# A change to a kernel

A Trainium2 kernel in Tile for eight cores. Each change is traced through the code before it is run; then its result is given, and at the end why.

## The inputs

From the reference program:

~~~python
kernel_name = 'mk_adj_resnorm_d4_adj_r2_ce3f48'
~~~

The reference program's inputs, by name, type and shape, before any split over the cores:

~~~text
x: bfloat16 [5120, 64]
adj: bfloat16 [5120, 5120]
L0_gnn_W_u: bfloat16 [64, 64]
L0_gnn_diag_u: bfloat16 [2048]
L0_gnn_par_u: bfloat16 [2]
L0_gnn_W_i: bfloat16 [64, 64]
L0_gnn_diag_i: bfloat16 [3072]
L0_gnn_par_i: bfloat16 [2]
L0_gnn_ln_gamma: bfloat16 [64]
L0_gnn_ln_beta: bfloat16 [64]
L2_gnn_W: bfloat16 [128, 64]
L2_gnn_b: bfloat16 [64]
L3_gnn_weight: bfloat16 [4, 64, 64]
L3_gnn_bias: bfloat16 [64]
~~~

## The kernel

This version passes the check below.

~~~python
from contextlib import ExitStack
import numpy as np
import ml_dtypes
import concourse.bass as bass
import concourse.tile as tile
from concourse import mybir
from concourse.masks import make_identity
BF = mybir.dt.bfloat16
F32 = mybir.dt.float32
ALU = mybir.AluOpType
ACTF = mybir.ActivationFunctionType
AX = mybir.AxisListType
ENG = mybir.EngineType
P = 128
NR = 8
MC = 5
F = 64
NPAN = 5
GROUPS = [list(range(8))]
LN_EPS = 1e-5
def input_shard_spec():
    c8 = ("core_a", "core_b", "hbm")
    return {"x": (c8, None), "adj": (c8, None)}
def _select_table():
    t = np.zeros((8, 40, 10), np.float32)
    for c in range(8):
        for m in range(5):
            q = c * 5 + m
            t[c, q, m if q < 16 else 5 + m] = 1.0
    return t.astype(ml_dtypes.bfloat16)
HOP = 0.13
PEHOP = 0.2
GATE = (15, 19)
LOADED = 23.06
HB = {0: (0, 0), 1: (1, 0), 2: (1, 1), 3: (2, 0), 4: (3, 0)}
HN = {0: 1, 1: 2, 2: 1, 3: 1}
class Order:
    def __init__(self, rings):
        self.free = {"pe": 0.0, "dve": 0.0, "act": 0.0, "pool": 0.0}
        self.done = {}
        self.waiting = {}
        self.ready = []
        self.count = 0
        self.rings = {tag: (n, []) for tag, n in rings.items()}
        self.wire = 0.0
        self.kind = None
    def add(self, key, eng, fn, deps=(), prio=0.0, at=0.0, slot=None, rel=None):
        deps = [d if isinstance(d, tuple) and len(d) == 2 and isinstance(d[1], float) else (d, None) for d in deps]
        t = dict(key=key, eng=eng, fn=fn, prio=(prio, self.count), at=at, slot=slot, rel=rel, left=0)
        self.count += 1
        for d, lat in deps:
            if d in self.done:
                self._arrive(t, d, lat)
            else:
                t["left"] += 1
                self.waiting.setdefault(d, []).append((t, lat))
        if not t["left"]:
            self.ready.append(t)
    def _arrive(self, t, d, lat):
        when, src = self.done[d]
        if lat is None:
            lat = 0.0 if src == "net" else PEHOP if "pe" in (src, t["eng"][0][0]) and not src == t["eng"][0][0] else HOP
            if src == "pe" and t["eng"][0][0] == "pe":
                lat = 0.0
        t["at"] = max(t["at"], when + lat)
    def _finish(self, key, when, src):
        self.done[key] = (when, src)
        for t, lat in self.waiting.pop(key, ()):
            self._arrive(t, key, lat)
            t["left"] -= 1
            if not t["left"]:
                self.ready.append(t)
    def run(self):
        while self.ready:
            cands = {}
            for t in self.ready:
                at = t["at"]
                if t["slot"]:
                    n, ring = self.rings[t["slot"]]
                    if len(ring) >= n:
                        if ring[-n] not in self.done:
                            continue
                        at = max(at, self.done[ring[-n]][0] + PEHOP)
                for e, dur in t["eng"]:
                    cands.setdefault(e, []).append((max(at, self.free[e]), t["prio"], dur, e, t))
            best = None
            for e, cs in cands.items():
                c = min(cs, key=lambda c: c[:2])
                if e == "pool":
                    c = min((d for d in cs if d[0] <= c[0] + 0.2), key=lambda c: (c[1], c[0]))
                if e in ("dve", "act"):
                    c = min((d for d in cs if d[0] <= c[0] + 0.3 * c[2]), key=lambda c: (c[1], c[0]))
                if best is None or c[:3] < best[:3]:
                    best = c
            start, _, dur, e, t = best
            if e == "pe":
                kind = t["slot"] == "q"
                dur += 0.11 * (kind != self.kind)
                self.kind = kind
                if start - self.free["pe"] > 0.3:
                    self.idle(int((16 if start < 9 else 15) * (start - self.free["pe"])))
            self.ready.remove(t)
            if t["slot"]:
                self.rings[t["slot"]][1].append(t["rel"])
            if len(t["eng"]) > 1:
                t["fn"](e)
            else:
                t["fn"]()
            self.free[e] = start + dur
            if e == "pool":
                go = max(start + 0.38, self.wire, min(LOADED, start + 4.2))
                self.wire = go + 0.364
                self._finish(t["key"], self.wire + 0.32, "net")
            else:
                self._finish(t["key"], start + dur, e)
        assert not self.waiting, list(self.waiting)[:5]
def kernel(tc, ins, outs):
    nc = tc.nc
    x, adj, out = ins["x"], ins["adj"], outs[0]
    table = nc.inline_tensor(_select_table(), name="chunk_select")
    with (
        tc.sbuf_pool(name="big", bufs=1) as big,
        tc.sbuf_pool(name="const", bufs=1) as cst,
        ExitStack() as late_pools,
        tc.manual_schedule(engines={ENG.PE, ENG.DVE, ENG.Activation, ENG.Pool, ENG.SP}),
    ):
        V, S, T = nc.vector, nc.scalar, nc.tensor
        early_pools = ExitStack()
        pacc = early_pools.enter_context(tc.psum_pool(name="pacc", bufs=1))
        ptr = early_pools.enter_context(tc.psum_pool(name="ptr", bufs=1))
        pz = early_pools.enter_context(tc.psum_pool(name="pz", bufs=1))
        pools = {}
        rings = {"tr": 3, "z": 1, "q": 3}
        turns = dict.fromkeys(rings, 0)
        def turn(tag, shape, dt, name):
            turns[tag] += 1
            pool = ptr if tag == "tr" else pz if tag == "z" else late("q")
            return pool.tile(shape, dt, name=name, tag=f"{tag}{turns[tag] % rings[tag]}")
        def late(which):
            if not pools:
                early_pools.close()
                pools["q"] = late_pools.enter_context(tc.psum_pool(name="psmall", bufs=1, reuse_waits="tile"))
                pools["acc"] = late_pools.enter_context(tc.psum_pool(name="pstage", bufs=1, reuse_waits="tile"))
            return pools[which]
        def sb(name, shape, dt=F32):
            return cst.tile(shape, dt, name=name)
        ident = sb("ident", [P, P], BF)
        make_identity(nc, ident[:])
        warm = sb("warm", [P, F], BF)
        V.memset(warm[:], 0.0)
        xb = sb("xb", [P, MC, F], BF)
        nc.sync.dma_start(out=xb[:], in_=x[:, :].rearrange("(m p) f -> p m f", p=P))
        wui = sb("wui", [F, 2, F], BF)
        d40 = sb("d40", [40, P], BF)
        par = sb("par", [P, 4], BF)
        nc.sync.dma_start(out=wui[:, 0, :], in_=ins["L0_gnn_W_u"][:, :])
        nc.gpsimd.dma_start(out=wui[:, 1, :], in_=ins["L0_gnn_W_i"][:, :])
        nc.gpsimd.dma_start(out=d40[0:16, :], in_=ins["L0_gnn_diag_u"][:].rearrange("(q p) -> q p", p=P))
        nc.gpsimd.dma_start(out=d40[16:40, :], in_=ins["L0_gnn_diag_i"][:].rearrange("(q p) -> q p", p=P))
        nc.sync.dma_start(out=par[:, 0:2], in_=ins["L0_gnn_par_u"][:].partition_broadcast(P))
        pid = S.partition_id()
        sel = sb("sel", [40, 10], BF)
        S.dma_start(out=sel[:], in_=table[bass.ds(pid, 1), :, :].rearrange("a q m -> (a q) m"))
        S.dma_start(out=par[:, 2:4], in_=ins["L0_gnn_par_i"][:].partition_broadcast(P))
        S.preload_act_table(ACTF.Sqrt)
        anat = {}
        gam = sb("gam", [P, F + 1], BF)
        vecs = sb("vecs", [P, 3, F], BF)
        for p in range(NPAN):
            for m in range(MC):
                t = big.tile([P, 1024], BF, name=f"an{p}_{m}")
                nc.sync.dma_start(out=t[:], in_=adj[m * P:(m + 1) * P, p * 1024:(p + 1) * 1024])
                anat[p, m] = t
            if p == 1:
                nc.sync.dma_start(out=gam[:, 0:F], in_=ins["L0_gnn_ln_gamma"][:].partition_broadcast(P))
                nc.sync.dma_start(out=vecs[:, 0, :], in_=ins["L0_gnn_ln_beta"][:].partition_broadcast(P))
        V.memset(gam[:, F:F + 1], 1.0)
        bet, b2v, b3v = (vecs[:, i, :] for i in range(3))
        w2 = sb("w2", [F, 2, F], BF)
        w3r = sb("w3r", [F, 4, F], BF)
        def late_loads(after):
            for dst, src in (
                (b2v, ins["L2_gnn_b"][:].partition_broadcast(P)),
                (b3v, ins["L3_gnn_bias"][:].partition_broadcast(P)),
                (w2[:, 0, :], ins["L2_gnn_W"][64:128, :]),
                (w2[:, 1, :], ins["L2_gnn_W"][0:64, :]),
                (w3r[:], ins["L3_gnn_weight"][:, :, :].rearrange("k i o -> i k o")),
            ):
                load = nc.sync.dma_start(out=dst, in_=src)
                tc.add_manual_dep(load.ins, after.ins.name, mybir.DependencyInfo(mybir.DependencyClass.Sync, mybir.DependencyReason.DATA), reason="late load")
        epsc, onec = sb("epsc", [P, 1]), sb("onec", [P, 1])
        V.memset(epsc[:], LN_EPS)
        V.memset(onec[:], 1.0)
        zg = [sb(f"zg{p}", [P, NR, 80], BF) for p in range(NPAN)]
        for t in zg:
            V.memset(t[:, :, 64:65], 1.0)
        zr = [sb(f"zr{p}", [P, NR, F], BF) for p in range(NPAN)]
        rw = sb("rw", [F, 3, F], BF)
        V.tensor_scalar(rw[:, 0, :], ident[0:64, 0:64], -1.0 / 64, None, ALU.add)
        cen = rw[:, 0, :]
        STAGES = ("x1", "y", "b3", "b2", "b1")
        ev = {(s, m): sb(f"ev_{s}{m}", [P, NR, F], BF) for s in STAGES for m in range(MC)}
        ev.update({("o", m): sb(f"ev_o{m}", [P, NR * F], BF) for m in range(MC)})
        shared = [t[:] for t in zg] + [t[:] for t in zr] + [t[:] for t in ev.values()]
        with tc.collective(replica_groups=GROUPS, shared_outs=shared, sems=2 * NPAN + 6 * MC) as cc:
            sems = list(cc.sems)
            od = Order(rings)
            def broadcast(dst, src, **pattern):
                s = sems.pop(0)
                inc = cc.remote_dma_broadcast_einops(dst, src, remote_sem=s, **pattern)
                cc.wait_inc(s, inc, acquire=[dst])
            def gather(key, dst, src, dep, prio):
                od.add(key, [("pool", 0.06)], lambda: broadcast(dst, src, repeat="R p f -> S p R f"), [dep], prio)
            def vec(key, dur, fn, deps, prio, at=0.0):
                od.add(key, [("dve", dur)], fn, deps, prio, at)
            def act(key, dur, fn, deps, prio, at=0.0):
                od.add(key, [("act", dur)], fn, deps, prio, at)
            wps = turn("tr", [F, F], F32, "wps")
            for _ in range(40):
                T.matmul(wps[:], lhsT=warm[:], rhs=warm[:], start=True, stop=True)
            od.free["pe"] = 2.5
            od.free["act"] = 3.5
            wm, pp, dsc = sb("wm", [F, 2]), sb("pp", [P, 2]), sb("dsc", [P, 2, MC])
            xt, e, et = sb("xt", [F, MC, P], BF), sb("e", [P, MC, F], BF), sb("et", [P, MC, F])
            ps = {}
            def emit_xt():
                ps["xt"] = turn("z", [F, MC, P], BF, "xtp")
                for m in range(MC):
                    T.transpose(ps["xt"][:, m, :], xb[:, m, :], ident[:])
            def emit_d():
                ps["d"] = turn("tr", [P, 10], F32, "dps")
                T.matmul(ps["d"][:], lhsT=d40[:], rhs=sel[:], start=True, stop=True)
            def emit_ep(i):
                ms = range(2 * i, min(2 * i + 2, MC))
                def f():
                    if i:
                        t = h_bank(1 + i)[:, 0:len(ms) * 3 * F].rearrange("p (m k f) -> p m k f", m=len(ms), k=3)
                    else:
                        t = turn("z", [P, 2, 3, F], F32, "ep0")
                    for j, m in enumerate(ms):
                        ps["e", m] = t[:, j, :, :]
                        T.matmul(t[:, j, :, :], lhsT=xt[:, m, :], rhs=rw[:], start=(j == 0), stop=(j == len(ms) - 1), skip_group_check=True)
                return f
            od.add("xtT", [("pe", 0.4)], emit_xt, prio=-5, at=2.5, slot="z", rel="xt")
            vec("xt", 0.4, lambda: V.tensor_copy(out=xt[:], in_=ps["xt"][:]), ["xtT"], -6)
            vec("wm", 0.14, lambda: V.tensor_reduce(wm[:], wui[:], AX.X, ALU.add), [], -5, at=3.0)
            vec("wc", 0.2, lambda: V.scalar_tensor_tensor(rw[:, 1:3, :], wm[:].unsqueeze(2).broadcast_to((F, 2, F)), -1.0 / 64, wui[:], ALU.mult, ALU.add), ["wm"], -5)
            vec("pp", 0.07, lambda: V.tensor_tensor(pp[:], par[:, 0:4:2], par[:, 1:4:2], ALU.mult), [], -5, at=4.1)
            for i in range(3):
                last = ("e", min(2 * i + 1, MC - 1))
                od.add(("ep", i), [("pe", 0.2)], emit_ep(i), ["xt", "wc"] + ["d"] * (i > 0), -5, slot=None if i else "z", rel=last)
            ex = sb("ex", [P, MC, F])
            for m in range(MC):
                act(("ex", m), 0.2, lambda m=m: S.copy(out=ex[:, m, :], in_=ps["e", m][:, 0, :]), [("ep", m // 2)], -5)
            od.add("d", [("pe", 0.06)], emit_d, [("ep", 0)], -4.5, at=4.4, slot="tr", rel="dsc1")
            for k in range(2):
                vec(f"dsc{k}", 0.13, lambda k=k: V.tensor_scalar(dsc[:, k, :], ps["d"][:, 5 * k:5 * k + 5], pp[:, k:k + 1], None, ALU.mult), ["d", "pp"], -5)
            for m in range(MC):
                vec(("et", m), 0.2, lambda m=m: V.scalar_tensor_tensor(et[:, m, :], ps["e", m][:, 1, :], dsc[:, 0, m:m + 1], ex[:, m, :], ALU.mult, ALU.add), ["dsc1", ("ex", m)], -4)
                vec(("e", m), 0.2, lambda m=m: V.scalar_tensor_tensor(e[:, m, :], ps["e", m][:, 2, :], dsc[:, 1, m:m + 1], et[:, m, :], ALU.mult, ALU.add), [("et", m)], -4)
            at, acc, seen = {}, {}, {}
            def flags(key, n):
                seen[key] = seen.get(key, 0) + 1
                return dict(start=seen[key] == 1, stop=seen[key] == n, skip_group_check=True)
            def h_bank(b):
                if b not in acc:
                    acc[b] = pacc.tile([P, 512], F32, name=f"acc_h{b}")
                return acc[b]
            def h_acc(o):
                b, j = HB[o]
                return b, h_bank(b)[:, j * 65:j * 65 + 65]
            def accumulator(s, o):
                if (s, o) not in acc:
                    acc[s, o] = late("acc").tile([P, F], F32, name=f"acc_{s}{o}", tag=f"acc{o}")
                return acc[s, o]
            def emit_t(p, m):
                def f():
                    tp = ps["T", p, m] = turn("tr", [P, 8, P], BF, f"tp{p}_{m}")
                    for b in range(8):
                        T.transpose(tp[:, b, :], anat[p, m][:, b * P:(b + 1) * P], ident[:])
                return f
            def emit_at(p, m):
                def f(eng):
                    t = at[p, m] = big.tile([P, 8, P], BF, name=f"at{p}_{m}")
                    if eng == "dve":
                        V.tensor_copy(out=t[:], in_=ps["T", p, m][:])
                    else:
                        S.copy(out=t[:], in_=ps["T", p, m][:])
                return f
            def emit_z(p, m):
                def f():
                    if ("z", p) not in ps:
                        ps["z", p] = turn("z", [P, NR, F], F32, f"zt{p}")
                    for b in range(8):
                        T.matmul(ps["z", p][:, b, :], lhsT=anat[p, m][:, b * P:(b + 1) * P], rhs=e[:, m, :], **flags(("z", p), 40))
                return f
            def emit_h(p, o):
                def f():
                    bank, a = h_acc(o)
                    for b in range(8):
                        T.matmul(a, lhsT=at[p, o][:, b, :], rhs=zg[p][:, b, 0:65], **flags(("h", bank), 40 * HN[bank]))
                return f
            zp, zm, gate = {}, {}, sb("gate", [1, 1], BF)
            for p in range(NPAN):
                for m in range(MC):
                    i = p * MC + m
                    arr = 4.5 + 0.795 * i + 0.2 * (i > 9)
                    od.add(("T", p, m), [("pe", 0.53)], emit_t(p, m), [("ep", 2)], prio=i + 0.5, at=arr, slot="tr", rel=("at", p, m))
                    od.add(("at", p, m), [("dve", 0.6), ("act", 0.9)], emit_at(p, m), [("T", p, m)], prio=i)
                    od.add(("z", p, m), [("pe", 0.265)], emit_z(p, m), [("e", m)], prio=i - 20, at=arr,
                           slot="z" if m == 0 else None, rel=("zp", p))
                    od.add(("h", p, m), [("pe", 0.265)], emit_h(p, m), [("at", p, m), ("zg", p)], prio=100 + m * NPAN + p)
                zp[p], zm[p] = sb(f"zp{p}", [P, NR, F], BF), sb(f"zm{p}", [P, F], BF)
                zdone = [("z", p, m) for m in range(MC)]
                def emit_zp(eng, p=p):
                    (V.tensor_copy if eng == "dve" else S.copy)(out=zp[p][:], in_=ps["z", p][:])
                def emit_zr(p=p):
                    if p < 2:
                        nc.gpsimd.tensor_copy(out=gate[:], in_=anat[GATE[p] // MC, GATE[p] % MC][0:1, 0:1])
                    broadcast(zr[p][:], zp[p][:], rearrange="R p S f -> S p R f")
                od.add(("zp", p), [("act", 0.5), ("dve", 0.6)], emit_zp, zdone, -3)
                od.add(("zr", p), [("pool", 0.06)], emit_zr, [("zp", p)], prio=-50, at=4.5 + 0.795 * (22 if p == 3 else GATE[min(p, 1)]))
                def reduce(p=p):
                    with nc.allow_low_precision("bf16 exchange operand"):
                        r = V.tensor_reduce(zm[p][:], zr[p][:].rearrange("p r f -> p f r"), AX.X, ALU.add)
                    if p == NPAN - 1:
                        late_loads(r)
                vec(("zm", p), 0.62, reduce, [("zr", p)], -3)
                gather(("zg", p), zg[p][:, :, 0:64], zm[p][:], ("zm", p), 0)
            xb2 = sb("xb2", [P, MC, F])
            bm, betc, b3c = sb("bm", [P, 2]), sb("betc", [P, F]), sb("b3c", [P, F])
            w3 = sb("w3", [F, 4, F], BF)
            cw3 = sb("cw3", [F, 4, F], BF)
            def emit_cp():
                ps["cp"] = turn("q", [F, 4, F], F32, "cp")
                T.matmul(ps["cp"][:], lhsT=cen, rhs=w3[:], start=True, stop=True)
            for i, (n, src, dst, at0, dep) in enumerate((("bet", bet, betc, 14.5, []), ("b3", b3v, b3c, 0.0, [(("zm", NPAN - 1), 4.0)]))):
                vec(n + "m", 0.14, lambda i=i, src=src: V.tensor_reduce(bm[:, i:i + 1], src, AX.X, ALU.add), dep, 90 + 200 * i, at=at0)
                vec(n + "c", 0.14, lambda i=i, src=src, dst=dst: V.scalar_tensor_tensor(dst[:], bm[:, i:i + 1].broadcast_to((P, F)), -1.0 / 64, src, ALU.mult, ALU.add), [n + "m"], 90 + 200 * i)
            vec("xb2", 0.4, lambda: V.scalar_tensor_tensor(xb2[:], ex[:], 2.0, betc[:].unsqueeze(1).broadcast_to((P, MC, F)), ALU.mult, ALU.add), ["betc"], 90)
            act("w3a", 0.2, lambda: S.copy(out=w3[:, 0, :], in_=w3r[:, 3, :]), [(("zm", NPAN - 1), 4.0)], 290)
            act("w3b", 0.2, lambda: S.copy(out=w3[:, 1, :], in_=w3r[:, 2, :]), [(("zm", NPAN - 1), 4.0)], 290)
            act("w3c", 0.2, lambda: S.copy(out=w3[:, 3, :], in_=w3r[:, 0, :]), [(("zm", NPAN - 1), 4.0)], 290)
            vec("w3d", 0.14, lambda: V.tensor_tensor(w3[:, 2, :], w3r[:, 1, :], w3r[:, 3, :], ALU.subtract), [(("zm", NPAN - 1), 4.0)], 290)
            wm3 = sb("wm3", [F, 4])
            od.add("cp", [("pe", 0.14)], emit_cp, ["w3a", "w3b", "w3c", "w3d", ("g", "x1", 3)], 200, slot="q", rel="cw3")
            vec("cwm", 0.33, lambda: V.tensor_reduce(wm3[:], ps["cp"][:], AX.X, ALU.add), ["cp"], 300)
            vec("cw3", 0.33, lambda: V.scalar_tensor_tensor(cw3[:], wm3[:].unsqueeze(2).broadcast_to((F, 4, F)), -1.0 / 64, ps["cp"][:], ALU.mult, ALU.add), ["cwm"], 300)
            rdeg = sb("rdeg", [P, MC])
            tdeg = sb("tdeg", [P, MC, F + 1])
            x1, x1p, x2, xa = sb("x1", [P, MC, F], BF), sb("x1p", [P, MC, F]), sb("x2", [P, MC, F]), sb("xa", [P, MC, F])
            u3, xw, fin = sb("u3", [P, MC, F], BF), sb("xw", [P, MC, 3, F]), sb("fin", [P, MC, F])
            finb = sb("finb", [P, MC, F], BF)
            def stats(key, o, u, dep, pr, eps=epsc[:], deps=[]):
                st, mv, sd = sb(f"{key}st{o}", [P, 6]), sb(f"{key}mv{o}", [P, 2]), sb(f"{key}sd{o}", [P, 1])
                vec((key + "st", o), 0.135, lambda: V.bn_stats(st[:], u), [dep], pr)
                vec((key + "mv", o), 0.075, lambda: V.bn_aggr(mv[:], st[:]), [(key + "st", o)], pr)
                act((key + "sd", o), 0.19, lambda: S.activation(sd[:], mv[:, 1:2], ACTF.Sqrt, bias=eps), [(key + "mv", o)] + deps, pr)
                vec((key + "rs", o), 0.075, lambda: V.reciprocal(sd[:], sd[:]), [(key + "sd", o)], pr)
                return mv[:, 0:1], sd[:]
            def through(key, o, srct, dep, rhs, width, pr, deps=[]):
                t = sb(f"{key}t{o}", [F, P], BF)
                def tr():
                    ps[key, "T", o] = turn("q", [F, P], BF, f"{key}tp{o}")
                    T.transpose(ps[key, "T", o][:], srct, ident[:])
                def cpy(eng):
                    (V.tensor_copy if eng == "dve" else S.copy)(out=t[:], in_=ps[key, "T", o][:])
                def mm():
                    ps[key, o] = turn("q", [P, width // F, F], F32, f"{key}p{o}")
                    T.matmul(ps[key, o][:], lhsT=t[:], rhs=rhs[:], start=True, stop=True)
                od.add((key + "T", o), [("pe", 0.07)], tr, [dep], pr, slot="q", rel=(key + "c", o))
                od.add((key + "c", o), [("act", 0.18), ("dve", 0.14)], cpy, [(key + "T", o)], pr)
                od.add((key + "mm", o), [("pe", width / 1950)], mm, [(key + "c", o)] + deps, pr, slot="q", rel=(key + "rel", o))
            def units_done(s, o):
                return [("h", p, m) for p in range(NPAN) for m in range(MC) if HB[m][0] == HB[o][0]] if s == "h" else [(s, o, k) for k in range(MC)]
            def epi0(o, pr):
                a = lambda: h_acc(o)[1]
                sq, var, sd, t, u = sb(f"sq{o}", [P, F]), sb(f"var{o}", [P, 1]), sb(f"sd0{o}", [P, 1]), tdeg[:, o, :], sb(f"u{o}", [P, F])
                act(("sq", o), 0.2, lambda: S.activation(sq[:], a()[:, 0:64], ACTF.Square, scale=0.125, accum_out=var[:]), units_done("h", o), pr)
                vec(("t", o), 0.135, lambda: V.tensor_tensor(t, a(), gam[:], ALU.mult), [("sq", m) for m in range(MC) if HB[m][0] == HB[o][0]], pr)
                act(("sd0", o), 0.19, lambda: S.activation(sd[:], var[:], ACTF.Sqrt, bias=epsc[:]), [("sq", o)], pr)
                en = sb(f"en0{o}", [P, 1])
                vec(("u0", o), 0.196, lambda: V.scalar_tensor_tensor(u[:], xb2[:, o, :], sd[:], t[:, 0:F], ALU.mult, ALU.add), [("sd0", o), ("t", o), "xb2"], pr)
                vec(("en0", o), 0.13, lambda: V.tensor_scalar(en[:], sd[:], sd[:], LN_EPS, ALU.mult, ALU.mult), [("sd0", o)], pr + 1)
                mean, rs = stats("l0", o, u[:], ("u0", o), pr, en[:], [("en0", o)])
                vec(("x1", o), 0.223, lambda: V.tensor_scalar(x1[:, o, :], u[:], mean, rs, ALU.subtract, ALU.mult), [("l0rs", o)], pr)
                gather(("g", "x1", o), ev["x1", o][:], x1[:, o, :], ("x1", o), pr)
                act(("x1p", o), 0.25, lambda: S.activation(x1p[:, o, :], x1[:, o, :], ACTF.Identity, scale=0.9, bias=onec[:]), [("x1", o)], pr + 60)
            yos = [sb(f"yo{o}", [P, F], BF) for o in range(MC)]
            def epi1(o, pr):
                a = lambda: acc["x1", o]
                j, os, u, us, c = sb(f"j1{o}", [P, F]), sb(f"os{o}", [P, 1]), sb(f"u1{o}", [P, F]), sb(f"us{o}", [P, 1]), sb(f"c{o}", [P, F], BF)
                vec(("os", o), 0.135, lambda: V.scalar_tensor_tensor(j[:], a()[:], -0.01, x1[:, o, :], ALU.mult, ALU.mult, accum_out=os[:]), units_done("x1", o), pr)
                act(("u1", o), 0.33, lambda: S.activation(u[:], x1p[:, o, :], ACTF.Identity, bias=os[:], accum_out=us[:]), [("os", o), ("x1p", o)], pr)
                vec(("c", o), 0.135, lambda: V.scalar_tensor_tensor(c[:], us[:].broadcast_to((P, F)), -1.0 / 64, u[:], ALU.mult, ALU.add), [("u1", o)], pr)
                j2, ssq, rs = sb(f"j1s{o}", [P, F]), sb(f"ssq{o}", [P, 1]), sb(f"l1rs{o}", [P, 1])
                through("y", o, c[:], ("c", o), w2, 128, pr)
                act(("l1sq", o), 0.24, lambda: S.activation(j2[:], c[:], ACTF.Square, scale=0.125, accum_out=ssq[:]), [("c", o)], pr + 1)
                act(("l1sd", o), 0.19, lambda: S.activation(rs[:], ssq[:], ACTF.Sqrt, bias=epsc[:]), [("l1sq", o)], pr + 1)
                vec(("l1rs", o), 0.075, lambda: V.reciprocal(rs[:], rs[:]), [("l1sd", o)], pr)
                yp = lambda k: ps["y", o][:, k, :]
                yo = yos[o]
                vec(("yo", o), 0.192, lambda: V.tensor_scalar(yo[:], yp(0), rs[:], None, ALU.mult), [("ymm", o), ("l1rs", o)], pr)
                gather(("g", "y", o), ev["y", o][:], yo[:], ("yo", o), pr)
                vec(("yrel", o), 0.196, lambda: V.scalar_tensor_tensor(xa[:, o, :], yp(1), rs[:], b2v, ALU.mult, ALU.add), [("yo", o)], pr + 5)
                act(("x2", o), 0.2, lambda: S.activation(x2[:, o, :], c[:], ACTF.Copy, scale=rs[:]), [("l1rs", o), ("c", o)], pr + 60)
            def epi2(o, pr):
                a = lambda: acc["y", o]
                zz, r, j, ss, bo = sb(f"zz{o}", [P, F]), sb(f"r{o}", [P, F]), sb(f"j2{o}", [P, F]), sb(f"ss{o}", [P, 1]), sb(f"bo3{o}", [P, F], BF)
                vec(("zz", o), 0.196, lambda: V.scalar_tensor_tensor(zz[:], a()[:], rdeg[:, o:o + 1], xa[:, o, :], ALU.mult, ALU.add), units_done("y", o) + [("yrel", o), "rdeg"], pr)
                vec(("ss", o), 0.135, lambda: V.scalar_tensor_tensor(j[:], zz[:], 0.0, zz[:], ALU.max, ALU.mult, accum_out=ss[:]), [("zz", o)], pr)
                act(("r", o), 0.147, lambda: S.activation(r[:], zz[:], ACTF.Relu), [("zz", o)], pr)
                act(("nr", o), 0.094, lambda: S.activation(ss[:], ss[:], ACTF.Sqrt), [("ss", o)], pr)
                vec(("nm", o), 0.07, lambda: V.tensor_scalar(ss[:], ss[:], 1e-12, None, ALU.max), [("nr", o)], pr)
                en = sb(f"en{o}", [P, 1])
                vec(("u3", o), 0.196, lambda: V.scalar_tensor_tensor(u3[:, o, :], x2[:, o, :], ss[:], r[:], ALU.mult, ALU.add), [("nm", o), ("r", o), ("x2", o)], pr)
                act(("en", o), 0.1, lambda: S.activation(en[:], ss[:], ACTF.Square, scale=LN_EPS ** 0.5), [("nm", o)], pr + 1)
                mean, rs = stats("l2", o, u3[:, o, :], ("u3", o), pr + 1, en[:], [("en", o)])
                through("b", o, u3[:, o, :], ("u3", o), cw3, 256, pr, ["cw3"])
                vec(("bo3", o), 0.192, lambda: V.tensor_scalar(bo[:], ps["b", o][:, 0, :], rs, None, ALU.mult), [("bmm", o), ("l2rs", o)], pr)
                gather(("g", "b3", o), ev["b3", o][:], bo[:], ("bo3", o), pr)
                act(("brel", o), 0.304, lambda: S.activation(xw[:, o, :, :], ps["b", o][:, 1:4, :], ACTF.Copy, scale=rs), [("bo3", o)], pr + 5)
                vec(("f0", o), 0.223, lambda: V.tensor_scalar(fin[:, o, :], u3[:, o, :], mean, rs, ALU.subtract, ALU.mult), [("l2rs", o), ("bo3", MC - 1)], pr + 150)
                vec(("f1", o), 0.135, lambda: V.tensor_tensor(fin[:, o, :], fin[:, o, :], xw[:, o, 2, :], ALU.add), [("f0", o), ("brel", o)], pr + 150)
                vec(("f2", o), 0.135, lambda: V.tensor_tensor(fin[:, o, :], fin[:, o, :], b3c[:], ALU.add), [("f1", o)], pr + 150)
            def epi34(s, nxt, o, pr):
                bo = sb(f"bo_{s}{o}", [P, F], BF)
                k = 0 if s == "b3" else 1
                vec((s, "bo", o), 0.196, lambda: V.scalar_tensor_tensor(bo[:], acc[s, o][:], 2.0, xw[:, o, k, :], ALU.mult, ALU.add), units_done(s, o) + [("brel", o)], pr)
                gather(("g", nxt, o), ev[nxt, o][:], bo[:], (s, "bo", o), pr)
                if s == "b3":
                    vec(("fin", o), 0.135, lambda: V.tensor_tensor(finb[:, o, :], fin[:, o, :], bo[:], ALU.subtract), [("f2", o), (s, "bo", o)], pr + 150)
            def epi5(o, pr):
                a, ob, sq, rs = lambda: acc["b1", o][:], sb(f"ob{o}", [P, F], BF), sb(f"sq5{o}", [P, F]), sb(f"rs5{o}", [P, 1])
                act(("sq5", o), 0.24, lambda: S.activation(sq[:], a(), ACTF.Square, scale=0.125, accum_out=rs[:]), units_done("b1", o), pr)
                act(("sd5", o), 0.19, lambda: S.activation(rs[:], rs[:], ACTF.Sqrt, bias=epsc[:]), [("sq5", o)], pr)
                vec(("rs5", o), 0.075, lambda: V.reciprocal(rs[:], rs[:]), [("sd5", o)], pr)
                vec(("ob", o), 0.192, lambda: V.tensor_scalar(ob[:], a(), rs[:], None, ALU.mult), [("rs5", o)], pr)
                def fin_out():
                    g = ev["o", o]
                    broadcast(g[:], ob[:], repeat="R (a b) f -> S (R a) (b f)", sizes=dict(b=8))
                    for m, eng in {2: (), 3: (), 4: ((3, S), (2, S), (4, nc.sync))}.get(o, ((o, nc.sync),)):
                        eng.dma_start(out=out[:, :].rearrange("(r m a b) f -> m r a (b f)", m=MC, a=16, b=8)[m], in_=ev["o", m][:])
                od.add(("g", "o", o), [("pool", 0.06)], fin_out, [("ob", o)], pr)
            def unit(s, o, k):
                def f():
                    a = accumulator(s, o)
                    if s == "b1" and k == MC - 1:
                        T.matmul(a[:], lhsT=ident[:], rhs=finb[:, o, :], **flags((s, o), 41))
                    for r in range(NR):
                        kc = r * MC + k
                        T.matmul(a[:], lhsT=at[kc // 8, o][:, kc % 8, :], rhs=ev[s, k][:, r, :], **flags((s, o), 41 if s in ("y", "b1") else 40))
                    if s == "y" and k == o:
                        T.matmul(a[:], lhsT=ident[:], rhs=yos[o][:], **flags((s, o), 41))
                return f
            for o in range(MC):
                epi0(o, 100 + o)
            vec("rd0", 0.07, lambda: V.tensor_scalar(rdeg[:], tdeg[:, :, F], 1.0, 1.0, ALU.add, ALU.max), [("x1", m) for m in range(MC)], 160)
            vec("rdeg", 0.08, lambda: V.reciprocal(rdeg[:], rdeg[:]), ["rd0"], 160)
            reads = {"x1": lambda o: [((n, m), -10.0) for n in ("t", "sq") for m in range(MC)], "y": lambda o: [("os", o)], "b3": lambda o: [("zz", o)],
                     "b2": lambda o: [("b3", "bo", o)], "b1": lambda o: [("b2", "bo", o)]}
            for i, s in enumerate(STAGES):
                base = 200 * (i + 1)
                for o in range(MC):
                    for k in range(MC):
                        prio = base + (20 + 5 * o + k if o > 2 else 9 + 2 * o + k if s == "x1" and k > 2 else k * 3 + o)
                        od.add((s, o, k), [("pe", 0.265)], unit(s, o, k), [("g", s, k)] + [("at", p, o) for p in range(NPAN)] + reads[s](o) + [("fin", o)] * (s == "b1" and k == MC - 1), prio)
                    pr = base - 50 + o
                    if s == "x1":
                        epi1(o, pr)
                    elif s == "y":
                        epi2(o, pr)
                    elif s == "b1":
                        epi5(o, pr)
                    else:
                        epi34(s, STAGES[i + 1], o, pr)
            def idle(n):
                if pools:
                    s = max((i for i, s in enumerate(STAGES) if ("g", s, 0) in od.done or (STAGES[max(i - 1, 0)], 0, MC - 1) in od.done), default=0)
                    s = STAGES[s]
                    if (s, 0) in seen or s == "x1" or not all(d in od.done for d in reads[s](0)):
                        return
                    t = accumulator(s, 0)
                elif ("h", 0) in seen:
                    return
                else:
                    t = h_acc(0)[1]
                for _ in range(n):
                    T.matmul(t[0:F, 0:F], lhsT=warm[:], rhs=warm[:], start=True, stop=True)
            od.idle = idle
            od.run()
~~~

## The check

Each version is built for the chip and then run in the instruction-level simulator with its race detector on. The run must end, and the outputs must be finite and agree with the reference within bounds. A version can fail by a data race, a semaphore race, a deadlock, NaN or inf, wrong values, a read of memory that it has not written, or a refusal by the build. The simulator fills memory that was never written with NaN and refuses most reads of bytes that still belong to an earlier tile. Tile gives a tile its slot at its first write; tiles of one tag take their slots in the order in which the code first writes them, while other ready work may be reordered; a deadlock over slots is found when the kernel is built.

## Change 1, to the kernel above

~~~diff
--- before.py
+++ after.py
@@ -43,7 +43,6 @@
         self.count = 0
         self.rings = {tag: (n, []) for tag, n in rings.items()}
         self.wire = 0.0
-        self.kind = None
     def add(self, key, eng, fn, deps=(), prio=0.0, at=0.0, slot=None, rel=None):
         deps = [d if isinstance(d, tuple) and len(d) == 2 and isinstance(d[1], float) else (d, None) for d in deps]
         t = dict(key=key, eng=eng, fn=fn, prio=(prio, self.count), at=at, slot=slot, rel=rel, left=0)
@@ -94,9 +93,6 @@
                     best = c
             start, _, dur, e, t = best
             if e == "pe":
-                kind = t["slot"] == "q"
-                dur += 0.11 * (kind != self.kind)
-                self.kind = kind
                 if start - self.free["pe"] > 0.3:
                     self.idle(int((16 if start < 9 else 15) * (start - self.free["pe"])))
             self.ready.remove(t)
@@ -176,14 +172,14 @@
                 nc.sync.dma_start(out=vecs[:, 0, :], in_=ins["L0_gnn_ln_beta"][:].partition_broadcast(P))
         V.memset(gam[:, F:F + 1], 1.0)
         bet, b2v, b3v = (vecs[:, i, :] for i in range(3))
-        w2 = sb("w2", [F, 2, F], BF)
+        w2 = sb("w2", [P, 2, F], BF)
         w3r = sb("w3r", [F, 4, F], BF)
         def late_loads(after):
             for dst, src in (
                 (b2v, ins["L2_gnn_b"][:].partition_broadcast(P)),
                 (b3v, ins["L3_gnn_bias"][:].partition_broadcast(P)),
-                (w2[:, 0, :], ins["L2_gnn_W"][64:128, :]),
-                (w2[:, 1, :], ins["L2_gnn_W"][0:64, :]),
+                (w2[0:F, 0, :], ins["L2_gnn_W"][64:128, :]),
+                (w2[0:F, 1, :], ins["L2_gnn_W"][0:64, :]),
                 (w3r[:], ins["L3_gnn_weight"][:, :, :].rearrange("k i o -> i k o")),
             ):
                 load = nc.sync.dma_start(out=dst, in_=src)
@@ -191,6 +187,11 @@
         epsc, onec = sb("epsc", [P, 1]), sb("onec", [P, 1])
         V.memset(epsc[:], LN_EPS)
         V.memset(onec[:], 1.0)
+        cpad, u3, cw3 = sb("cpad", [P, MC, P], BF), sb("u3", [P, MC, P], BF), sb("cw3", [P, 4, F], BF)
+        V.memset(cpad[:, :, F:P], 0.0)
+        V.memset(u3[:, :, F:P], 0.0)
+        V.memset(w2[F:P, :, :], 0.0)
+        V.memset(cw3[F:P, :, :], 0.0)
         zg = [sb(f"zg{p}", [P, NR, 80], BF) for p in range(NPAN)]
         for t in zg:
             V.memset(t[:, :, 64:65], 1.0)
@@ -330,7 +331,6 @@
             xb2 = sb("xb2", [P, MC, F])
             bm, betc, b3c = sb("bm", [P, 2]), sb("betc", [P, F]), sb("b3c", [P, F])
             w3 = sb("w3", [F, 4, F], BF)
-            cw3 = sb("cw3", [F, 4, F], BF)
             def emit_cp():
                 ps["cp"] = turn("q", [F, 4, F], F32, "cp")
                 T.matmul(ps["cp"][:], lhsT=cen, rhs=w3[:], start=True, stop=True)
@@ -345,11 +345,11 @@
             wm3 = sb("wm3", [F, 4])
             od.add("cp", [("pe", 0.14)], emit_cp, ["w3a", "w3b", "w3c", "w3d", ("g", "x1", 3)], 200, slot="q", rel="cw3")
             vec("cwm", 0.33, lambda: V.tensor_reduce(wm3[:], ps["cp"][:], AX.X, ALU.add), ["cp"], 300)
-            vec("cw3", 0.33, lambda: V.scalar_tensor_tensor(cw3[:], wm3[:].unsqueeze(2).broadcast_to((F, 4, F)), -1.0 / 64, ps["cp"][:], ALU.mult, ALU.add), ["cwm"], 300)
+            vec("cw3", 0.33, lambda: V.scalar_tensor_tensor(cw3[0:F, :, :], wm3[:].unsqueeze(2).broadcast_to((F, 4, F)), -1.0 / 64, ps["cp"][:], ALU.mult, ALU.add), ["cwm"], 300)
             rdeg = sb("rdeg", [P, MC])
             tdeg = sb("tdeg", [P, MC, F + 1])
             x1, x1p, x2, xa = sb("x1", [P, MC, F], BF), sb("x1p", [P, MC, F]), sb("x2", [P, MC, F]), sb("xa", [P, MC, F])
-            u3, xw, fin = sb("u3", [P, MC, F], BF), sb("xw", [P, MC, 3, F]), sb("fin", [P, MC, F])
+            xw, fin = sb("xw", [P, MC, 3, F]), sb("fin", [P, MC, F])
             finb = sb("finb", [P, MC, F], BF)
             def stats(key, o, u, dep, pr, eps=epsc[:], deps=[]):
                 st, mv, sd = sb(f"{key}st{o}", [P, 6]), sb(f"{key}mv{o}", [P, 2]), sb(f"{key}sd{o}", [P, 1])
@@ -359,9 +359,9 @@
                 vec((key + "rs", o), 0.075, lambda: V.reciprocal(sd[:], sd[:]), [(key + "sd", o)], pr)
                 return mv[:, 0:1], sd[:]
             def through(key, o, srct, dep, rhs, width, pr, deps=[]):
-                t = sb(f"{key}t{o}", [F, P], BF)
+                t = sb(f"{key}t{o}", [P, P], BF)
                 def tr():
-                    ps[key, "T", o] = turn("q", [F, P], BF, f"{key}tp{o}")
+                    ps[key, "T", o] = turn("q", [P, P], BF, f"{key}tp{o}")
                     T.transpose(ps[key, "T", o][:], srct, ident[:])
                 def cpy(eng):
                     (V.tensor_copy if eng == "dve" else S.copy)(out=t[:], in_=ps[key, "T", o][:])
@@ -389,13 +389,13 @@
             yos = [sb(f"yo{o}", [P, F], BF) for o in range(MC)]
             def epi1(o, pr):
                 a = lambda: acc["x1", o]
-                j, os, u, us, c = sb(f"j1{o}", [P, F]), sb(f"os{o}", [P, 1]), sb(f"u1{o}", [P, F]), sb(f"us{o}", [P, 1]), sb(f"c{o}", [P, F], BF)
+                j, os, u, us, c = sb(f"j1{o}", [P, F]), sb(f"os{o}", [P, 1]), sb(f"u1{o}", [P, F]), sb(f"us{o}", [P, 1]), cpad[:, o, 0:F]
                 vec(("os", o), 0.135, lambda: V.scalar_tensor_tensor(j[:], a()[:], -0.01, x1[:, o, :], ALU.mult, ALU.mult, accum_out=os[:]), units_done("x1", o), pr)
                 act(("u1", o), 0.33, lambda: S.activation(u[:], x1p[:, o, :], ACTF.Identity, bias=os[:], accum_out=us[:]), [("os", o), ("x1p", o)], pr)
-                vec(("c", o), 0.135, lambda: V.scalar_tensor_tensor(c[:], us[:].broadcast_to((P, F)), -1.0 / 64, u[:], ALU.mult, ALU.add), [("u1", o)], pr)
+                vec(("c", o), 0.135, lambda: V.scalar_tensor_tensor(c, us[:].broadcast_to((P, F)), -1.0 / 64, u[:], ALU.mult, ALU.add), [("u1", o)], pr)
                 j2, ssq, rs = sb(f"j1s{o}", [P, F]), sb(f"ssq{o}", [P, 1]), sb(f"l1rs{o}", [P, 1])
-                through("y", o, c[:], ("c", o), w2, 128, pr)
-                act(("l1sq", o), 0.24, lambda: S.activation(j2[:], c[:], ACTF.Square, scale=0.125, accum_out=ssq[:]), [("c", o)], pr + 1)
+                through("y", o, cpad[:, o, :], ("c", o), w2, 128, pr)
+                act(("l1sq", o), 0.24, lambda: S.activation(j2[:], c, ACTF.Square, scale=0.125, accum_out=ssq[:]), [("c", o)], pr + 1)
                 act(("l1sd", o), 0.19, lambda: S.activation(rs[:], ssq[:], ACTF.Sqrt, bias=epsc[:]), [("l1sq", o)], pr + 1)
                 vec(("l1rs", o), 0.075, lambda: V.reciprocal(rs[:], rs[:]), [("l1sd", o)], pr)
                 yp = lambda k: ps["y", o][:, k, :]
@@ -403,7 +403,7 @@
                 vec(("yo", o), 0.192, lambda: V.tensor_scalar(yo[:], yp(0), rs[:], None, ALU.mult), [("ymm", o), ("l1rs", o)], pr)
                 gather(("g", "y", o), ev["y", o][:], yo[:], ("yo", o), pr)
                 vec(("yrel", o), 0.196, lambda: V.scalar_tensor_tensor(xa[:, o, :], yp(1), rs[:], b2v, ALU.mult, ALU.add), [("yo", o)], pr + 5)
-                act(("x2", o), 0.2, lambda: S.activation(x2[:, o, :], c[:], ACTF.Copy, scale=rs[:]), [("l1rs", o), ("c", o)], pr + 60)
+                act(("x2", o), 0.2, lambda: S.activation(x2[:, o, :], c, ACTF.Copy, scale=rs[:]), [("l1rs", o), ("c", o)], pr + 60)
             def epi2(o, pr):
                 a = lambda: acc["y", o]
                 zz, r, j, ss, bo = sb(f"zz{o}", [P, F]), sb(f"r{o}", [P, F]), sb(f"j2{o}", [P, F]), sb(f"ss{o}", [P, 1]), sb(f"bo3{o}", [P, F], BF)
@@ -413,14 +413,14 @@
                 act(("nr", o), 0.094, lambda: S.activation(ss[:], ss[:], ACTF.Sqrt), [("ss", o)], pr)
                 vec(("nm", o), 0.07, lambda: V.tensor_scalar(ss[:], ss[:], 1e-12, None, ALU.max), [("nr", o)], pr)
                 en = sb(f"en{o}", [P, 1])
-                vec(("u3", o), 0.196, lambda: V.scalar_tensor_tensor(u3[:, o, :], x2[:, o, :], ss[:], r[:], ALU.mult, ALU.add), [("nm", o), ("r", o), ("x2", o)], pr)
+                vec(("u3", o), 0.196, lambda: V.scalar_tensor_tensor(u3[:, o, 0:F], x2[:, o, :], ss[:], r[:], ALU.mult, ALU.add), [("nm", o), ("r", o), ("x2", o)], pr)
                 act(("en", o), 0.1, lambda: S.activation(en[:], ss[:], ACTF.Square, scale=LN_EPS ** 0.5), [("nm", o)], pr + 1)
-                mean, rs = stats("l2", o, u3[:, o, :], ("u3", o), pr + 1, en[:], [("en", o)])
+                mean, rs = stats("l2", o, u3[:, o, 0:F], ("u3", o), pr + 1, en[:], [("en", o)])
                 through("b", o, u3[:, o, :], ("u3", o), cw3, 256, pr, ["cw3"])
                 vec(("bo3", o), 0.192, lambda: V.tensor_scalar(bo[:], ps["b", o][:, 0, :], rs, None, ALU.mult), [("bmm", o), ("l2rs", o)], pr)
                 gather(("g", "b3", o), ev["b3", o][:], bo[:], ("bo3", o), pr)
                 act(("brel", o), 0.304, lambda: S.activation(xw[:, o, :, :], ps["b", o][:, 1:4, :], ACTF.Copy, scale=rs), [("bo3", o)], pr + 5)
-                vec(("f0", o), 0.223, lambda: V.tensor_scalar(fin[:, o, :], u3[:, o, :], mean, rs, ALU.subtract, ALU.mult), [("l2rs", o), ("bo3", MC - 1)], pr + 150)
+                vec(("f0", o), 0.223, lambda: V.tensor_scalar(fin[:, o, :], u3[:, o, 0:F], mean, rs, ALU.subtract, ALU.mult), [("l2rs", o), ("bo3", MC - 1)], pr + 150)
                 vec(("f1", o), 0.135, lambda: V.tensor_tensor(fin[:, o, :], fin[:, o, :], xw[:, o, 2, :], ALU.add), [("f0", o), ("brel", o)], pr + 150)
                 vec(("f2", o), 0.135, lambda: V.tensor_tensor(fin[:, o, :], fin[:, o, :], b3c[:], ALU.add), [("f1", o)], pr + 150)
             def epi34(s, nxt, o, pr):
~~~

### Trace

1. The diff in order, without judgement.
   - `Order.__init__` and `run`: `self.kind` and the `dur += 0.11 * (kind != self.kind)` term go, so modelled PE times and possibly the emission order change.
   - `w2` becomes [128,2,64] BF. The two late loads now target `w2[0:F, ...]`.
   - New `cpad` [128,5,128] BF. `u3` moves up and widens to [128,5,128]. `cw3` moves up and becomes [128,4,64]. Four `V.memset` lines are added.
   - The old `cw3` and `u3` definitions go, and the `cw3` writer targets `cw3[0:F, :, :]`.
   - `through`: `t` and its PSUM transpose tile become [128,128], with the same `q` tags.
   - `epi1`: `c` becomes the slice `cpad[:, o, 0:F]`, and the transpose reads `cpad[:, o, :]`.
   - `epi2`: vector work uses `u3[:, o, 0:F]`, while the transpose takes all 128 columns.

2. Can the new PE timing emit an instruction before its producer? `add` counts each missing key in `left`. A task reaches `ready` only when `left` is 0, and `_finish` runs after `t["fn"]()`. A shorter `dur` can move a task but never ahead of a key in its `deps`. The first PE task of the Order, `xtT`, has no key dependencies and reads `xb`, whose DMA is emitted earlier. A middle item, `("h", 2, 1)`, needs `("at", 2, 1)` and `("zg", 2)`. The last, `("b1", 4, 4)`, needs `("g","b1",4)` and `("fin", 4)`. Every engine's stream therefore follows one topological order, which closes a cycle between in-order queues.

3. Could the order break the slot rings? For `q`, n = 3 and a candidate is skipped while `ring[-n] not in self.done`. `rel` is appended in the same step in which `fn` calls `turn`, so ring order equals tag order q1, q2, q0. The fourth `q` tile waits for the first one's `rel`, such as `("yc", o)`, the copy reading the transpose, or `"cw3"`. That reader is already emitted when the slot is reused, on any timing.

4. Can `late` close the early pools too soon under the new times? Its callers are x1 units, `cp`, and the later units, `through` or `idle` later on. Each x1 unit lists all five `t` and `sq` keys through `reads["x1"]`; the latency -10.0 loosens only the modelled time, not the emission. `cp` needs `("g","x1",3)`, which does not itself name `("sq",4)`. After `("h",4,3)` the remaining h work for column 4 is 0.265 of PE time, then `sq` 0.2 and `t` 0.135. The x1 path for 3 needs about 1.3 of engine work plus hops, and then the network adds at least 0.38 + 0.364 + 0.32. The reads of bank 3 are therefore emitted well ahead, and dropping a 0.11 term does not turn that round.

5. `idle` may fire at other times. Before the first h it writes `h_acc(0)[1]`, bank tile 0, guarded by `("h", 0) in seen`; the `ep` tiles of i = 1 and 2 use banks 2 and 3. Later it writes `accumulator(s, 0)` only when `(s, 0)` is unseen and every `reads[s](0)` key is done. For s = "y" that is `("os", 0)`, the sole PSUM reader of `acc["x1",0]`. The first real unit then issues `start=True`, which per the Trainium skill's PSUM page clears the bank's bits and overwrites. No stale sum survives.

6. Semaphore count: zr 5, zg 5, and x1, y, b3, b2, b1, o at 5 each give 40, and `sems=2 * NPAN + 6 * MC` is 10 + 30 = 40. All cores trace the same program, so the popping order matches between them.

7. Who writes `cpad` before the transpose? `V.memset(cpad[:, :, F:P], 0.0)` fills columns 64 to 127 for all five o before the Order runs. The task `("c", o)` fills `cpad[:, o, 0:F]`, and `yT` depends on it. For o = 0 and o = 4 alike the 128 columns read are 64 plus 64, all written. Tile supplies the DVE-to-PE semaphores, and slices of different o do not overlap.

8. `u3`: the memset covers columns 64 to 127, and task `("u3", o)` covers 0 to 63. `bT` depends on that task. `stats` and `f0` read `0:F` only, so the mean and variance still run over 64 values. No old reader of full `u3` rows is left outside the transpose.

9. `w2`: rows 0 to 63 come from the two DMAs, rows 64 to 127 from `V.memset(w2[F:P, :, :], 0.0)`. Both precede `ymm` in emission, since `late_loads` runs inside `reduce` for panel 4. The memset and the DMAs touch different partitions, so neither can erase the other.

10. `cw3`: rows 0 to 63 are written by the task `"cw3"`, which is listed in `through("b", ...)`'s `deps`; rows 64 to 127 by the memset. The writer's operands are [64,4,64] on all sides, with one PSUM input (`ps["cp"]`) and one SBUF input (`wm3`), both from partition 0.

11. Shapes and legality in `through`. The transpose takes [128,128] BF with a 128 by 128 identity into a [128,128] BF tile, 256 B per partition in one bank. Pairs of bf16 fall on aligned words at unit step. `cpy` moves 128 rows into `t`. `mm` contracts K = 128 with outputs [128,2,64] or [128,4,64] F32, 512 B or 1024 B, within 2 KiB. The `q` tags still take 3 banks and `acc0` to `acc4` 5, making 8.

12. Are the numbers unchanged? Rows 64 to 127 of `t` are transposed zeros, and the weight rows there are zero, so the added half of each sum is 0 × 0 = 0. Steps 7 to 10 name a writer for every byte of `cpad`, `u3`, `w2` and `cw3`.

13. The quadrant hazard: the new memsets starting at partition 64 have no SBUF inputs, so they are not the two-input instruction in the Trainium skill's VectorE page. The changed `c`, `u3` and `cw3` instructions keep all operands at partition 0.

14. Space: `cpad` adds 1280 B, `u3` grows 640 B, five `c` tiles of 128 B go, and `t` keeps 256 B per partition. The net growth is about 1.25 KiB. The large parts are `an` and `at` at 102400 B, `ev` at 30720 B, and zg, zr, zp at 16640 B; with roughly 30 to 35 KiB of smaller tiles the total stays well below about 208 KiB.

15. The riskiest new access is the K = 128 matmul reading the padding of `t`, `w2` and `cw3`. The four memsets, emitted before any Order task, close it. The altered schedule keeps its key and ring guards. The forecast is that the version passes, with residual doubt about emission timing alone.

Verdict before the run: it passes the check (chance of passing: 92 in 100).

### Result

The version deadlocked.

~~~text
concourse.bass_interp.DeadlockException: Deadlock detected!
Tile u3_358 (needed by I-1297, InstTensorScalarPtr from kernel.py::383) is waiting for a slot of tag 'u3' (without tag= or offset=, a tile's tag is its name) of pool 'const' (bufs=1); all of that tag's slots are held by u3_196.
If the tiles on a line above must be live at the same time, raise bufs= for their tag or give some of them another tag.
Core 0, ins I-1301, InstTensorScalarPtr from kernel.py::384 deadlocked waiting for instruction I-1297, InstTensorScalarPtr from kernel.py::383 to start in instruction I-1301
Core 0, ins I-1303, InstBNStats from kernel.py::356 deadlocked waiting for instruction I-1297, InstTensorScalarPtr from kernel.py::383 to complete in instruction I-1303
Core 0, ins I-1303, InstBNStats from kernel.py::356 deadlocked waiting for instruction I-1301, InstTensorScalarPtr from kernel.py::384 to start in instruction I-1303
Core 0, ins I-1305, InstTensorTensor from kernel.py::380 deadlocked waiting for instruction I-1303, InstBNStats from kernel.py::356 to start in instruction I-1305
Core 0, ins I-1308, BassTilePoolBoundary (release boundary of pool pacc) from kernel.py::137 deadlocked waiting for instruction I-1305, InstTensorTensor from kernel.py::380 to complete in instruction I-1308
Core 0, ins I-1308, BassTilePoolBoundary (release boundary of pool pacc) from kernel.py::137 deadlocked waiting for instruction I-2951, BassTileRelease from test.py::544 to start in instruction I-1308
Core 0, ins I-1309, BassTilePoolBoundary (alloc boundary of pool psmall) from kernel.py::138 deadlocked waiting for instruction I-1308, BassTilePoolBoundary (release boundary of pool pacc) from kernel.py::137 to start in instruction I-1309
Core 0, ins I-1312, BassTilePoolBoundary (alloc boundary of pool pstage) from kernel.py::139 deadlocked waiting for instruction I-1308, BassTilePoolBoundary (release boundary of pool pacc) from kernel.py::137 to start in instruction I-1312
[cut]
~~~

## Trying a fix

The message says u3_358, needed by I-1297 at line 383, waits for tag 'u3' of pool 'const' (bufs=1), held by u3_196. Line 383 is the `("u0", o)` task; its tile is `sb(f"u{o}", [P, F])`, so `epi0(3)` also names one "u3". Before the change the wide `u3` was first written in `epi2`, after the small tile's last use. Now `V.memset(u3[:, :, F:P], 0.0)` writes it first, and its last readers, `bT` and `f0`, come after `("u0", 3)`: a cycle. I-1301, I-1303, I-1305 and the pacc boundary I-1308 queue behind it. With the early memset, the two tiles need separate slots, for example by separate tags. Renaming the wide one suffices and keeps the early memset. `cpad`, `w2` and `cw3` match no formatted name.

~~~diff
--- before.py
+++ after.py
@@ -188,5 +188,5 @@
         V.memset(epsc[:], LN_EPS)
         V.memset(onec[:], 1.0)
-        cpad, u3, cw3 = sb("cpad", [P, MC, P], BF), sb("u3", [P, MC, P], BF), sb("cw3", [P, 4, F], BF)
+        cpad, u3, cw3 = sb("cpad", [P, MC, P], BF), sb("u3pad", [P, MC, P], BF), sb("cw3", [P, 4, F], BF)
         V.memset(cpad[:, :, F:P], 0.0)
         V.memset(u3[:, :, F:P], 0.0)
~~~

With the tag "u3pad" the wide tile owns its slot, and the tile of `epi0(3)` is the only one left under "u3", so I-1297 no longer waits. Emission order does not depend on names. The extra slot costs 256 B per partition, well within the space left. A second fault could hide behind the deadlock in the later stages, such as the K = 128 matmuls, but every padded byte has a writer. Chance of passing: 93 in 100.

The patched version passed the check.

The run confirms that two tags end the deadlock and that no second fault lay behind it for the check; the patched version was not run on a chip. It cures the fault for the check and gives up only the sharing of one slot, 256 B per partition, while the padding and the early memset stay. Renaming the tile that `epi0` makes with `sb(f"u{o}", [P, F])` is another place to mend.

## Why change 1 failed

`sb` passes no `tag=`, so a tile's name is its tag, as the message states, and `bufs=1` gives that tag one slot, taken at the first write in code order. Before the change the wide tile's first write was the task `("u3", o)`. Its keys lead back through `x2`, `zz` and the gathers to the `x1` tasks, which read epi0's tile last, so the slot had always been released by then.

On a chip. The build stops while the instructions are being ordered, so no program exists and nothing reaches a chip.

The trace in hindsight. Step 8 says nothing false of the bytes, but it left out the deciding question. It asks who wrote `u3`'s bytes and answers with the memset and the task, but treats `u3` as one tile. It does not look for the string `u3` among the names that the f-strings passed to `sb` give. The name in `epi0`, the pool `cst` with `bufs=1` and the moved first write are all printed, so the clash could be seen before any run.

Step 2's conclusion was too wide: keys in `deps` order the tasks, but slot waits for `const` tiles are not keys, so a topological emission order does not exclude a cycle. Step 3 covered only the tags in `rings`, and step 15's "key and ring guards" inherits the gap, so its forecast of a pass, with doubt about emission timing alone, is false.

Step 14's net growth of 1280 B holds for the change as run, and the patched version adds 256 B to it. Its 30 to 35 KiB for the smaller tiles is too low: the printed shapes give more than 41 KiB. The total of about 190 KiB is still below 208 KiB, so its conclusion that the tiles fit stands.

To carry over. When a change adds or renames a tile, reads one later, or writes one earlier, as with a new memset before the main work, expand every f-string name in its pool for the loop's values and look for the same name. With one slot per name, two tiles whose lives did not overlap before may now overlap. That is a deadlock when the last use of the tile that holds the slot must itself wait for the first write of the other.
